# Layer-1 attention score products moved from the Vector engine to GpSimd, with a second product buffer and a new semaphore

A Trainium2 kernel in raw Bass, reviewed for correctness before it was run.

## The reference

~~~python
import numpy as np
import jax
import jax.numpy as jnp
def _softmax(x, axis=-1):
    return jax.nn.softmax(x, axis=axis)
def _gelu(x):
    return jax.nn.gelu(x, approximate=True)
def _silu(x):
    return jax.nn.silu(x)
def _sigmoid(x):
    return jax.nn.sigmoid(x)
def _layernorm(x, axis=-1, eps=1e-05):
    m = jnp.mean(x, axis=axis, keepdims=True)
    v = jnp.var(x, axis=axis, keepdims=True)
    return (x - m) / jnp.sqrt(v + eps)
def _scatter_add(tgt, idx, src, axis=0):
    return tgt.at[idx].add(src)
def _segment_sum(src, seg, n):
    return jax.ops.segment_sum(src, seg, n)
kernel_name = 'mk_flamingo_gated_d1_seqx_r8_921037'
def setup_inputs(seed: int=0):
    np.random.seed(seed)
    _w = jnp.asarray
    def _rec_inputs():
        import jax
        import jax.numpy as jnp
        _rk = jax.random.key(seed)
        x = 0.01048 + 0.1018 * jax.random.normal(jax.random.fold_in(_rk, 1), (4, 256, 256), jnp.float32)
        _lenS = 256 - jax.random.randint(jax.random.fold_in(_rk, 7), (4,), 0, max(1, 256 // 4) + 1, jnp.int32)
        _lenS2 = 256 - jax.random.randint(jax.random.fold_in(_rk, 8), (4,), 0, max(1, 256 // 4) + 1, jnp.int32)
        _ctx_512P = jax.random.normal(jax.random.fold_in(_rk, 11), (4, 16, 64), jnp.float32)
        _ctx_512c = jax.random.dirichlet(jax.random.fold_in(_rk, 511), 0.3 * jnp.ones((16,), jnp.float32), (4, 256))
        _ctx_512t = jnp.einsum('bsk,bkd->bsd', _ctx_512c, _ctx_512P)
        _ctx_512t = _ctx_512t * jax.lax.rsqrt(jnp.mean(jnp.square(_ctx_512t)) + 1e-12) * 0.953939
        ctx_512 = -0.000292821 + 1.00034 * (_ctx_512t + 0.3 * jax.random.normal(jax.random.fold_in(_rk, 611), (4, 256, 64), jnp.float32))
        _g = jax.random.normal(jax.random.fold_in(_rk, 9001), (2, 1), jnp.float32)
        _g = jnp.sign(_g) * jnp.maximum(jnp.abs(_g), 1.0) + (_g == 0) * 1.0
        g_xattn = _g[0]
        g_ffn = _g[1]
        return (x, ctx_512, g_xattn, g_ffn)
    x, ctx_512, g_xattn, g_ffn = _rec_inputs()
    def _L0_xattn_setup():
        import jax, jax.numpy as jnp
        import numpy as np
        LRELU_ALPHA = 0.2
        MASK_VAL = -10000000000.0
        B, N, F_IN = (4, 256, 64)
        H, F_OUT = (8, 32)
        F_HID = H * F_OUT
        def gat_layer(x, adj, W, a_self, a_neigh, b):
            feat = jnp.einsum('nf,hfo->hno', x, W)
            attn_self = jnp.einsum('hno,ho->hn', feat, a_self)
            attn_neigh = jnp.einsum('hno,ho->hn', feat, a_neigh)
            e = attn_self[:, :, None] + attn_neigh[:, None, :]
            e = jax.nn.leaky_relu(e, LRELU_ALPHA)
            e = e + MASK_VAL * (1.0 - adj)[None, :, :]
            alpha = jax.nn.softmax(e, axis=-1)
            out = jnp.einsum('hnm,hmo->hno', alpha, feat) + b[:, None, :]
            out = jnp.transpose(out, (1, 0, 2)).reshape(out.shape[1], -1)
            return jax.nn.elu(out)
        key = jax.random.key(seed)
        ks = jax.random.split(key, 10)
        feats = jax.random.normal(ks[0], (B, N, F_IN), dtype=jnp.float32)
        a = (jax.random.uniform(ks[1], (B, N, N)) < 0.01).astype(jnp.float32)
        adj = jnp.maximum(a, jnp.eye(N, dtype=jnp.float32)[None])
        s0 = 1.0 / np.sqrt(F_IN)
        s1 = 1.0 / np.sqrt(F_HID)
        return {'feats': feats, 'adj': adj, 'W0': jax.random.normal(ks[2], (H, F_IN, F_OUT), dtype=jnp.float32) * s0, 'a_self0': jax.random.normal(ks[3], (H, F_OUT), dtype=jnp.float32) * 0.1, 'a_neigh0': jax.random.normal(ks[4], (H, F_OUT), dtype=jnp.float32) * 0.1, 'b0': jnp.zeros((H, F_OUT), dtype=jnp.float32), 'W1': jax.random.normal(ks[5], (H, F_HID, F_OUT), dtype=jnp.float32) * s1, 'a_self1': jax.random.normal(ks[6], (H, F_OUT), dtype=jnp.float32) * 0.1, 'a_neigh1': jax.random.normal(ks[7], (H, F_OUT), dtype=jnp.float32) * 0.1, 'b1': jnp.zeros((H, F_OUT), dtype=jnp.float32)}
    _L0_xattn_all = _L0_xattn_setup()
    _L0_xattn_in = {k: v for k, v in _L0_xattn_all.items() if k in ('W0', 'a_self0', 'a_neigh0', 'b0', 'W1', 'a_self1', 'a_neigh1', 'b1')}
    del _L0_xattn_all
    def _L0_ffn_setup():
        import jax, jax.numpy as jnp
        import numpy as np
        DIM = 256
        EXPERT_DIM = 128
        N_EXPERTS = 16
        TOPK = 2
        N_SHARED = 1
        B, T = (4, 256)
        key = jax.random.key(seed)
        ks = jax.random.split(key, 9)
        s = 0.02
        return {'x': jax.random.normal(ks[0], (B, T, DIM), jnp.float32), 'router_w': jax.random.normal(ks[1], (N_EXPERTS, DIM), jnp.float32) * s, 'router_bias': jnp.zeros((N_EXPERTS,), jnp.float32), 'Wu': jax.random.normal(ks[2], (N_EXPERTS, DIM, EXPERT_DIM), jnp.float32) * s, 'Wg': jax.random.normal(ks[3], (N_EXPERTS, DIM, EXPERT_DIM), jnp.float32) * s, 'Wd': jax.random.normal(ks[4], (N_EXPERTS, EXPERT_DIM, DIM), jnp.float32) * s, 'Su': jax.random.normal(ks[5], (N_SHARED, DIM, EXPERT_DIM * TOPK), jnp.float32) * s, 'Sg': jax.random.normal(ks[6], (N_SHARED, DIM, EXPERT_DIM * TOPK), jnp.float32) * s, 'Sd': jax.random.normal(ks[7], (N_SHARED, EXPERT_DIM * TOPK, DIM), jnp.float32) * s}
    _L0_ffn_all = _L0_ffn_setup()
    _L0_ffn_in = {k: v for k, v in _L0_ffn_all.items() if k in ('router_w', 'router_bias', 'Wu', 'Wg', 'Wd', 'Su', 'Sg', 'Sd')}
    del _L0_ffn_all
    return {'x': x, 'ctx_512': ctx_512, 'g_xattn': g_xattn, 'g_ffn': g_ffn, 'L0_xattn_W0': _L0_xattn_in['W0'], 'L0_xattn_a_self0': _L0_xattn_in['a_self0'], 'L0_xattn_a_neigh0': _L0_xattn_in['a_neigh0'], 'L0_xattn_b0': _L0_xattn_in['b0'], 'L0_xattn_W1': _L0_xattn_in['W1'], 'L0_xattn_a_self1': _L0_xattn_in['a_self1'], 'L0_xattn_a_neigh1': _L0_xattn_in['a_neigh1'], 'L0_xattn_b1': _L0_xattn_in['b1'], 'L0_ffn_router_w': _L0_ffn_in['router_w'], 'L0_ffn_router_bias': _L0_ffn_in['router_bias'], 'L0_ffn_Wu': _L0_ffn_in['Wu'], 'L0_ffn_Wg': _L0_ffn_in['Wg'], 'L0_ffn_Wd': _L0_ffn_in['Wd'], 'L0_ffn_Su': _L0_ffn_in['Su'], 'L0_ffn_Sg': _L0_ffn_in['Sg'], 'L0_ffn_Sd': _L0_ffn_in['Sd']}
def reference(x, ctx_512, g_xattn, g_ffn, L0_xattn_W0, L0_xattn_a_self0, L0_xattn_a_neigh0, L0_xattn_b0, L0_xattn_W1, L0_xattn_a_self1, L0_xattn_a_neigh1, L0_xattn_b1, L0_ffn_router_w, L0_ffn_router_bias, L0_ffn_Wu, L0_ffn_Wg, L0_ffn_Wd, L0_ffn_Su, L0_ffn_Sg, L0_ffn_Sd):
    import jax
    import jax.numpy as jnp
    def _L0_xattn_ref(feats, adj, W0, a_self0, a_neigh0, b0, W1, a_self1, a_neigh1, b1):
        import jax, jax.numpy as jnp
        import numpy as np
        LRELU_ALPHA = 0.2
        MASK_VAL = -10000000000.0
        B, N, F_IN = (4, 256, 64)
        H, F_OUT = (8, 32)
        F_HID = H * F_OUT
        def gat_layer(x, adj, W, a_self, a_neigh, b):
            feat = jnp.einsum('nf,hfo->hno', x, W)
            attn_self = jnp.einsum('hno,ho->hn', feat, a_self)
            attn_neigh = jnp.einsum('hno,ho->hn', feat, a_neigh)
            e = attn_self[:, :, None] + attn_neigh[:, None, :]
            e = jax.nn.leaky_relu(e, LRELU_ALPHA)
            e = e + MASK_VAL * (1.0 - adj)[None, :, :]
            alpha = jax.nn.softmax(e, axis=-1)
            out = jnp.einsum('hnm,hmo->hno', alpha, feat) + b[:, None, :]
            out = jnp.transpose(out, (1, 0, 2)).reshape(out.shape[1], -1)
            return jax.nn.elu(out)
        def per_graph(x, a):
            h = gat_layer(x, a, W0, a_self0, a_neigh0, b0)
            return gat_layer(h, a, W1, a_self1, a_neigh1, b1)
        return jax.vmap(per_graph)(feats, adj)
    def _L0_ffn_ref(x, router_w, router_bias, Wu, Wg, Wd, Su, Sg, Sd):
        import jax, jax.numpy as jnp
        import numpy as np
        DIM = 256
        EXPERT_DIM = 128
        N_EXPERTS = 16
        TOPK = 2
        N_SHARED = 1
        B, T = (4, 256)
        Bx, Tx, D = x.shape
        flat = x.reshape(Bx * Tx, D)
        logits = flat @ router_w.T
        scores = jax.nn.softmax(logits, axis=-1)
        _, topk_idx = jax.lax.top_k(logits + router_bias, TOPK)
        topk_scores = jnp.take_along_axis(scores, topk_idx, axis=-1)
        topk_scores = topk_scores / topk_scores.sum(-1, keepdims=True)
        combine = jnp.einsum('nk,nke->ne', topk_scores, jax.nn.one_hot(topk_idx, N_EXPERTS, dtype=scores.dtype))
        out = jnp.zeros_like(flat)
        for e in range(N_EXPERTS):
            h = jax.nn.silu(flat @ Wu[e]) * (flat @ Wg[e])
            out = out + combine[:, e:e + 1] * (h @ Wd[e])
        for s in range(N_SHARED):
            out = out + jax.nn.silu(flat @ Su[s]) * (flat @ Sg[s]) @ Sd[s]
        return out.reshape(Bx, Tx, D)
    x = x + jnp.tanh(g_xattn[0]) * _L0_xattn_ref(ctx_512, _layernorm(x, axis=-1), L0_xattn_W0, L0_xattn_a_self0, L0_xattn_a_neigh0, L0_xattn_b0, L0_xattn_W1, L0_xattn_a_self1, L0_xattn_a_neigh1, L0_xattn_b1)
    x = x + jnp.tanh(g_ffn[0]) * _L0_ffn_ref(_layernorm(x, axis=-1), L0_ffn_router_w, L0_ffn_router_bias, L0_ffn_Wu, L0_ffn_Wg, L0_ffn_Wd, L0_ffn_Su, L0_ffn_Sg, L0_ffn_Sd)
    return x
_drawn_inputs = setup_inputs
def setup_inputs(seed=0):
    import zlib
    import numpy as np
    out = dict(_drawn_inputs(seed))
    spreads = {'L0_xattn_b0': (0.0, 0.1), 'L0_xattn_b1': (0.0, 0.1), 'L0_ffn_router_bias': (0.0, 0.8)}
    factors = {'L0_ffn_router_w': 3.919, 'L0_ffn_Wu': 3.734, 'L0_ffn_Wg': 3.658, 'L0_ffn_Wd': 3.674}
    for name, (base, spread) in spreads.items():
        noise = np.random.default_rng([zlib.crc32(name.encode()), seed]).standard_normal(out[name].shape)
        drawn = base * np.exp(spread * noise) if base else spread * noise
        out[name] = jnp.asarray(drawn.astype(out[name].dtype))
    for name, factor in factors.items():
        out[name] = (out[name] * factor).astype(out[name].dtype)
    return out
~~~

## The kernel before

This version passed the check below.

Parts that the change does not touch are left out, as marked.

~~~python
from contextlib import ExitStack
import concourse.bass as bass
from concourse import mybir
F32 = mybir.dt.float32
F32R = mybir.dt.float32r
U32 = mybir.dt.uint32
I32 = mybir.dt.int32
ALU = mybir.AluOpType
ACT = mybir.ActivationFunctionType
AX = mybir.AxisListType
P = 128
HEADS, F_OUT = 8, 32
SLOPE = 0.2
MASK_SCALE = 1.0e10
EPS = 1.0e-5
ROOM = 36.0
EXPERTS, SHARED = 16, 2
STEPS = EXPERTS + SHARED
PAIRS = HEADS // 2
TOP = 2
HALF = P // 2
BOTH, X_SLOTS, Y_SLOTS, R_SLOTS, W_SLOTS, W_AHEAD = 6, 9, 4, 8, 6, 2
UNITS = ((0, 0), (1, 0), (2, 0), (3, 0), (0, 1), (1, 1), (2, 1), (3, 1))
MASK_SLOT = {0: 1, 1: 2, 2: 3}
SLOT = {u: k for k, u in enumerate(UNITS)}
GROUPS = 4
def flamingo_block(nc, x, ctx_t, gates, w0, w1, a_self, a_neigh, b0, b1, router_t, router_bias,
                   wu, wg, su, sg, wd, sd, out):
    B, N, D = x.shape
    T = N // P
    C = D // P
    HF = HEADS * F_OUT
    HO = F_OUT + 1
    F_IN = ctx_t.shape[1]
    LAYERS = 2
    NU = len(UNITS)
    TOKENS = B * N
    TILES = (TOKENS * TOP // HALF + EXPERTS) // 2
    TOGETHER = [(0,)] + [(j, j + 1) for j in range(1, TILES - 1, 2)] + [(TILES - 1,)]
    SHARED_STEPS = SHARED * B
    EARLY, BEGUN = SHARED_STEPS // 2, SHARED_STEPS - SHARED
    RW = D + 2
    x_rows = nc.dram_tensor("x_rows", [EXPERTS * TOKENS + P, RW], F32)
    y_tok = nc.dram_tensor("y_tok", [Y_SLOTS * P + TOP * TOKENS, D], F32)
# ... lines 45 to 47 left out
    with ExitStack() as ctx:
        def sb(name, shape, dt=F32):
            return ctx.enter_context(nc.sbuf_tensor(name, shape, dt))
        def psum(name, shape):
            return ctx.enter_context(nc.psum_tensor(name, shape, F32))
        def sem(name):
            return ctx.enter_context(nc.semaphore(name))
# ... lines 55 to 74 left out
        of_top = sb("of_top", [P, 1])
        w_raw = [sb("w0_raw", [F_IN + 1, 1, HF]), sb("w1_raw", [P, C, HF])]
        b1_bc = sb("b1_bc", [P, HF])
        w_rows = [sb("w0_rows", [F_IN + 1, 1, P]), sb("w1_rows", [P, C, P])]
        w_score = sb("w_score", [P, C, HEADS])
        w_prod = sb("w_prod", [P, C, HF])
        a_all = sb("a_all", [P, 2 * LAYERS, HF])
        a_bc = [[a_all[:, 2 * i + n, :] for n in range(2)] for i in range(LAYERS)]
        gate_raw = sb("gate_raw", [P, 2])
        gate = sb("gate", [P, 2])
# ... lines 85 to 110 left out
        t_nat = sb("t_nat", [P, 2, C, 3, HEADS])
        feat_raw = sb("feat_raw", [P, C, HF])
        feat = sb("feat", [P, 2, C, HEADS, HO])
        prob = sb("prob", [P, 4, C, N])
        pv_t = sb("pv_t", [P, PAIRS, N])
        inv_sum = sb("inv_sum", [P, T, HEADS])
        z = sb("z", [P, T, HF])
        earlier_f = z[:, 0, 0:P]
        att = sb("att", [P, T, HF])
        h1_t = sb("h1_t", [P, 2, C, N])
        n_var = sb("n_var", [P, B, T])
# ... lines 122 to 152 left out
        th, hid_out = a_all[:, 0:2], a_all[:, 2:4]
        hid = w_prod
        x_in = sb("x_in", [P, X_SLOTS, RW])
        xt = sb("xt", [P, 2, C, P])
        up_now = sb("up_now", [P, W_SLOTS, 2, C * P])
        down_now = sb("down_now", [P, W_SLOTS, D])
        th_r, hid_r = (mask[:, i, :].rearrange("p (b q) -> p b q", b=2) for i in range(2))
        h_r, ht_r = (x_less[:, i, :].rearrange("p (b q) -> p b q", b=2) for i in range(2))
        y_sb = pv_t
        y_got = [t[:].rearrange("p a c n -> p (a c n)").rearrange("p (g k f) -> p g k f", g=2, k=TOP)[:, i]
                 for t in (prob, mask_t) for i in range(2)]
        ps_edge = [psum(f"ps_edge{i}", [P, 2, N]) for i in range(2)]
        ps_rows = psum("ps_rows", [P, 2, N])
        ps_own = ps_rows[:, 1, 0:1]
        ps_feat = psum("ps_feat", [P, C, HF])
        ps_pv = psum("ps_pv", [P, PAIRS, N])
        ps_nat = psum("ps_nat", [P, T, 512])
        ps_mix = ps_nat[:, 0, :]
        ps_route = ps_feat[:].rearrange("p c f -> p (c f)")
        ps_ranks = [ps_rows[:, 0, 0:T * EXPERTS].rearrange("p (t e) -> p t e", t=T)] * (B - 1)
        ps_ranks.append(ps_nat[:, 1, P:P + (T + 1) * EXPERTS].rearrange("p (t e) -> p t e", t=T + 1))
        ps_acc = [ps_pv[:, T * i:T * (i + 1)] for i in range(2)]
        ps_xt = [ps_nat[:, 0, 0:N].rearrange("p (c q) -> p c q", c=C), ps_nat[:, 1, 0:N].rearrange("p (c q) -> p c q", c=C)]
        ps_ht = [ps_rows[:, 0, 0:P], ps_feat[:, 0, 0:P]]
        ps_y = [ps_pv[:, 0, :], ps_pv[:, 2, :]]
        x_landed = [sem(f"x{a}_landed") for a in range(B)]
        ctx_landed = [sem(f"ctx{a}_landed") for a in range(B)]
        gates_landed = sem("gates_landed")
        gat_landed = [sem(f"gat{i}_landed") for i in range(LAYERS)]
        router_landed = sem("router_landed")
        up_landed, down_landed = sem("up_landed"), sem("down_landed")
        out_stored = sem("out_stored")
        pool_const, const_ready = sem("pool_const"), sem("const_ready")
        gate_ready = sem("gate_ready")
        gat_ready, masks_ready, sel_ready = sem("gat_ready"), sem("masks_ready"), sem("sel_ready")
        router_const, zeros_ready, zeroed = sem("router_const"), sem("zeros_ready"), sem("zeroed")
        dve_step, pool_step = sem("dve_step"), sem("pool_step")
        m_var_ready, x_max_ready, m_scale_ready = sem("m_var_ready"), sem("x_max_ready"), sem("m_scale_ready")
        less_ready = sem("less_ready")
        mask_ready, mask_turned, mask_t_ready = sem("mask_ready"), sem("mask_turned"), sem("mask_t_ready")
        xg_ready = sem("xg_ready")
        rows_ready, feat_ps, row_max_ready, row_terms = (sem("rows_ready"), sem("feat_ps"),
                                                         sem("row_max_ready"), sem("row_terms"))
        own_max_ready = sem("own_max_ready")
        rows_exp, rows_r_ready, rows_t_ready = sem("rows_exp"), sem("rows_r_ready"), sem("rows_t_ready")
        rows_q_ready, t_ps, t_nat_ready = sem("rows_q_ready"), sem("t_ps"), sem("t_nat_ready")
        t_bias_ready = sem("t_bias_ready")
        raw_ready, weight_ready, feat_ready = sem("raw_ready"), sem("weight_ready"), sem("feat_ready")
        pv_zeroed, edge_ready, p_done, pv_done = (sem("pv_zeroed"), sem("edge_ready"), sem("p_done"),
                                                  sem("pv_done"))
        pv_out, pv_turned = [sem(f"pv_out{i}") for i in range(2)], sem("pv_turned")
        elu_exp = sem("elu_exp")
        half_z, half_exp, half_elu, half_sum = sem("half_z"), sem("half_exp"), sem("half_elu"), sem("half_sum")
        z_done, elu_act, elu_sum, z_turned, h1_ready = (sem("z_done"), sem("elu_act"), sem("elu_sum"),
                                                        sem("z_turned"), sem("h1_ready"))
        last_shift = sem("last_shift")
        x2_ready, n_var_ready, n_rstd_ready = sem("x2_ready"), sem("n_var_ready"), sem("n_rstd_ready")
        xhat_ready, xhat_turned, xhat_copied = sem("xhat_ready"), sem("xhat_turned"), sem("xhat_copied")
        x_t_ready = sem("x_t_ready")
        logits_ready, rexp_in, rexp_out = sem("logits_ready"), sem("rexp_in"), sem("rexp_out")
        rows_named, weighed_ready = sem("rows_named"), sem("weighed_ready")
        hot_ready, logits_read = sem("hot_ready"), sem("logits_read")
        ranks_ready, pos_ready = sem("ranks_ready"), sem("pos_ready")
        scattered = [sem(f"scattered{a}") for a in range(B)]
        table_ready = sem("table_ready")
        table_turned, table_i_ready = sem("table_turned"), sem("table_i_ready")
# ... lines 219 to 231 left out
        W = B * C * N
        clears = ((EXPERTS * TOKENS + P) * RW + P * W - 1) // (P * W)
        def unit(k):
            return UNITS[k] if 0 <= k < NU else (None, None)
        def graph_after(k, layer):
            a, i = unit(k)
            return a if i == layer else None
        @block.sync
        def _(sp):
            def load_graph(a):
                sp.dma_start(x_res[:, a], x_view[a]).then_inc(x_landed[a], 16)
                sp.dma_start(xc_t[0:F_IN, a, :], ctx_t[a]).then_inc(ctx_landed[a], 16)
            sp.dma_start(w_raw[0][0:F_IN], w0.rearrange("(c p) n -> p c n", p=F_IN)).then_inc(gat_landed[0], 16)
            sp.dma_start(a_bc[0][0][0:F_IN], a_self[0].partition_broadcast(F_IN)).then_inc(gat_landed[0], 16)
            sp.dma_start(xc_t[0:F_IN, 0, :], ctx_t[0]).then_inc(ctx_landed[0], 16)
            load_graph(1)
            sp.dma_start(gate_raw[:], gates.partition_broadcast(P)).then_inc(gates_landed, 16)
            load_graph(2)
            sp.dma_start(w_raw[1][:], w1.rearrange("(c p) n -> p c n", p=P)).then_inc(gat_landed[1], 16)
            sp.dma_start(a_bc[1][0], a_self[1].partition_broadcast(P)).then_inc(gat_landed[1], 16)
            sp.dma_start(a_bc[1][1], a_neigh[1].partition_broadcast(P)).then_inc(gat_landed[1], 16)
            sp.dma_start(b1_bc[:], b1.partition_broadcast(P)).then_inc(gat_landed[1], 16)
            load_graph(3)
            sp.dma_start(rt_raw[:], router_t.rearrange("(c p) e -> p c e", p=P)).then_inc(router_landed, 16)
# ... lines 256 to 276 left out
            def load_tile(j):
# ... lines 278 to 280 left out
                if j >= X_SLOTS:
                    sp.wait_ge(y_row_ready, j - X_SLOTS + 1)
                    sp.wait_ge(y_ready, j - X_SLOTS + 1)
                for i in range(1 if j < BOTH else 2):
                    sp.dma_start(x_in[HALF * i:HALF * (i + 1), j % X_SLOTS, :],
                                 x_rows[bass.ds(x_of[i][j], HALF), :]
# ... lines 287 to 297 left out
            for g in range(B - 1):
                if g == 1:
                    sp.wait_ge(one_added, TOP)
                else:
                    sp.wait_ge(rows_out, 1 + g // 2)
                sp.dma_start(out_view[g], x_res[:, g]).then_inc(out_stored, 16)
# ... lines 304 to 308 left out
        def _(pool):
            steps = [0]
            def link(ins):
                ins.then_inc(pool_step, 1)
                steps[0] += 1
# ... lines 314 to 319 left out
            pool.memset(minus_half[:], -0.5).then_inc(const_ready, 1)
            pool.memset(ones[:].bitcast(F32), 1.0).then_inc(const_ready, 1)
            pool.wait_ge(pool_const, 5)
            pool.affine_select(out=ident[:], in_=ident[:], compare_op=ALU.not_equal, fill=1.0, base=0,
                               pattern=[[-1, P]], channel_multiplier=1).then_inc(const_ready, 1)
            pool.affine_select(out=pick[:, 0:3], in_=pick[:, 0:3], compare_op=ALU.not_equal, fill=1.0, base=-8,
                               pattern=[[-1, 3], [-4, 2], [-32, GROUPS]], channel_multiplier=1
                               ).then_inc(const_ready, 1)
            pool.affine_select(out=pick[:, 3:5], in_=pick[:, 3:5], compare_op=ALU.not_equal, fill=1.0, base=0,
                               pattern=[[-1, 2], [-4, 2], [-32, GROUPS]], channel_multiplier=1
                               ).then_inc(const_ready, 1)
            both = shift[:].rearrange("p (g q) -> p g q", g=GROUPS)[:, :, 0:16].rearrange("p g (u q) -> p g u q", u=2)
            pool.affine_select(out=both, in_=both, compare_op=ALU.not_equal, fill=1.0, base=0,
                               pattern=[[-32, GROUPS], [0, 2], [-1, 8]], channel_multiplier=1
                               ).then_inc(const_ready, 1)
            pool.iota(expert_id[:], pattern=[[1, EXPERTS]], base=0, channel_multiplier=0,
                      allow_small_or_imprecise_dtypes=True).then_inc(const_ready, 1)
            pool.memset(x_t[:], 0.0).then_inc(zeros_ready, 1)
            pool.wait_ge(const_ready, 8)
            def mask_scale(a):
                pool.wait_ge(x_landed[a], 16)
                if a:
                    pool.wait_ge(x_max_ready, a)
                    pool.wait_ge(mask_ready, a)
                    for t in range(T):
                        pool.tensor_scalar(x_less[:, t], x_res[:, a, t], x_max[:, a, t:t + 1], None, ALU.subtract)
                pool.wait_ge(m_var_ready, a + 1)
                link(pool.tensor_tensor(m_rstd[:, a], m_var[:, a], minus_half[:], ALU.pow))
                pool.tensor_scalar(m_scale[:, a], m_rstd[:, a], MASK_SCALE, None, ALU.mult
                                   ).then_inc(m_scale_ready, 1)
            def rows_split(k):
                pool.wait_ge(rows_exp, k + 1)
                if k >= 2:
                    pool.wait_ge(edge_ready, PAIRS * (k - 1))
                pool.tensor_tensor(rows_r[:, k % 2], rows_q[:], rows_h[:].bitcast(F32), ALU.subtract
                                   ).then_inc(rows_r_ready, 1)
            def scale_features(k):
                i = UNITS[k][1]
                pool.wait_ge(raw_ready, k + 1)
                raw = feat_raw[:].rearrange("p c (h o) -> p c h o", h=HEADS)
                if i == 1:
                    pool.wait_ge(gat_landed[1], 64)
                    link(pool.tensor_tensor(feat_raw[:], feat_raw[:],
                                            b1_bc[:].unsqueeze(1).to_broadcast([P, C, HF]), ALU.add))
                pool.wait_ge(weight_ready, k + 1)
                if k >= 2:
                    pool.wait_ge(pv_done, PAIRS * (k - 1))
                weight = feat[:, k % 2, :, :, F_OUT:HO]
                pool.tensor_tensor(feat[:, k % 2, :, :, 0:F_OUT], raw,
                                   weight.to_broadcast([P, C, HEADS, F_OUT]), ALU.mult
                                   ).then_inc(feat_ready, 1)
            def norm_rstd(a):
                pool.wait_ge(n_var_ready, a + 1)
                if a == B - 1:
                    pool.tensor_tensor(n_rstd[:, a], n_var[:, a], minus_half[:], ALU.pow).then_inc(n_rstd_ready, 1)
                    return
                link(pool.tensor_tensor(n_rstd[:, a], n_var[:, a], minus_half[:], ALU.pow))
                for t in range(T):
                    last = pool.tensor_scalar(n_shift[:, a, t:t + 1], meanvar[:, t, 0:1], n_rstd[:, a, t:t + 1],
                                              -1.0, ALU.mult, ALU.mult)
                last.then_inc(n_rstd_ready, 1)
            def name_rows(a):
# ... lines 382 to 403 left out
                pool.wait_ge(pos_ready, a + 1)
                pool.wait_ge(xhat_copied, a + 1)
                pool.wait_ge(weighed_ready, a + 1)
                pool.wait_ge(rows_named, a + 1)
                if a == 0:
                    pool.wait_ge(zeroed, 16 * clears)
                for t in ts:
                    for k in range(TOP):
                        pool.indirect_dma_start(
                            x_rows[:], bass.IndirectOffsetOnAxis(pos[:, a, k, t:t + 1], 0), rows_of[a][:, k, t, :], None
                        ).then_inc(scattered[a], 16)
            def send(j):
                pool.wait_ge(y_row_ready, j + 1)
                pool.wait_ge(y_ready, j + 1)
                pool.indirect_dma_start(
                    y_tok[:], bass.IndirectOffsetOnAxis(y_row[:, j % R_SLOTS:j % R_SLOTS + 1], 0),
                    y_sb[:, j % Y_SLOTS, :], None).then_inc(y_sent[j % Y_SLOTS], 16)
            def bring_one():
                g = 1
                for k in range(TOP):
                    pool.wait_ge(y_landed[g][k], 16)
                    if k == 0:
                        pool.wait_ge(base_ready, g + 1)
                    else:
                        pool.wait_ge(one_added, 1)
                    pool.tensor_tensor(x_res[:, g].rearrange("p t d -> p (t d)"), y_got[g][:, k],
                                       x_res[:, g].rearrange("p t d -> p (t d)"), ALU.add).then_inc(one_added, 1)
            mask_scale(0)
            router_constants()
            rows_split(0)
            scale_features(0)
            mask_scale(1)
            for a in range(2):
                name_rows(a)
            for k in range(NU):
                if graph_after(k - 2, 1) is not None:
                    norm_rstd(graph_after(k - 2, 1))
                if k + 1 < NU:
                    rows_split(k + 1)
                if k + 2 < B:
                    mask_scale(k + 2)
                if k + 1 < NU:
                    scale_features(k + 1)
                else:
                    scatter(0)
            norm_rstd(2)
            name_rows(2)
            name_rows(3)
            scatter(1)
            norm_rstd(3)
            scatter(2)
            scatter(3)
            for j in range(TILES):
                send(j)
            bring_one()
        @block.scalar
        def _(act):
            def row_exps(k):
                act.wait_ge(own_max_ready, k + 1)
                act.activation(t_over[:], ps_own, ACT.Relu, bias=row_max[:, 0:1]).then_inc(row_terms, 1)
                act.activation(own[:], ps_own, ACT.Copy, scale=of_s[:, 0:1]).then_inc(row_terms, 1)
                act.wait_ge(row_terms, 3 * k + 1)
                act.activation(top[:], row_max[:], ACT.Identity, bias=t_over[:, 0:1], scale=SLOPE / (1.0 - SLOPE)
# ... lines 467 to 505 left out
            def elu(k):
# ... lines 507 to 510 left out
                if k - turned:
                    act.wait_ge(x2_ready, k - turned)
                act.activation(att[:], z[:], ACT.Exp).then_inc(elu_exp, 1)
                act.wait_ge(elu_exp, k + 1)
                act.activation(z[:], z[:], ACT.Relu).then_inc(elu_act, 1)
            def last_elu():
                act.wait_ge(x2_ready, B - 1)
                for t in range(T):
                    act.wait_ge(half_z, t + 1)
                    act.activation(att[:, t], z[:, t], ACT.Exp).then_inc(half_exp, 1)
                    act.wait_ge(half_exp, t + 1)
                    act.activation(z[:, t], z[:, t], ACT.Relu).then_inc(half_elu, 1)
# ... lines 523 to 528 left out
            def mask_exp(a):
                act.wait_ge(m_scale_ready, a + 1)
                if a:
                    act.wait_ge(mask_turned, a)
                else:
                    act.wait_ge(less_ready, 1)
                for t in range(T):
# ... lines 536 to 628 left out
            def tile_y(j):
# ... lines 630 to 632 left out
                act.activation(y_sb[:, j % Y_SLOTS], ps_y[j % 2], ACT.Copy,
                               scale=x_in[:, j % X_SLOTS, D + 1:D + 2]).then_inc(y_ready, 1)
            act.dma_start(a_bc[0][1][0:F_IN], a_neigh[0].partition_broadcast(F_IN)).then_inc(gat_landed[0], 16)
            act.dma_start(w_raw[0][F_IN:F_IN + 1, 0, :], b0.partition_broadcast(1)).then_inc(gat_landed[0], 16)
            act.dma_start(x_res[:, 0], x_view[0]).then_inc(x_landed[0], 16)
            act.wait_ge(masks_ready, 1)
            act.activation(sel_row[:], of_head[:].unsqueeze(2).to_broadcast([P, HEADS, P]), ACT.Copy
                           ).then_inc(sel_ready, 1)
            row_exps(0)
# ... lines 642 to 711 left out
            for g in range(2, len(TOGETHER) + 1):
                if g < len(TOGETHER) - 1:
                    for j in TOGETHER[g - 1]:
                        tile_ht(j)
                    for i, j in enumerate(TOGETHER[g]):
                        tile_tanh(j)
                        if i < len(TOGETHER[g + 1]):
                            tile_xt(TOGETHER[g + 1][i])
                else:
                    if g < len(TOGETHER):
                        tile_tanh(TOGETHER[g][0])
# ... lines 723 to 733 left out
        def _(dve):
# ... lines 735 to 738 left out
            def settle():
                dve.wait_ge(dve_step, marks[0])
            def link(ins):
                mark(ins)
                settle()
            def row_masks():
                dve.wait_ge(const_ready, 8)
                mark(dve.tensor_reduce(kind[:], pick[:], AX.X, ALU.add))
                mark(dve.tensor_tensor(of_head[:], pick[:, 3, :], pick[:, 4, :], ALU.add))
                mark(dve.memset(t_room[:], ROOM))
                settle()
                mark(dve.tensor_tensor(of_own[:], kind[:, 3:4], kind[:, 4:5], ALU.add))
                mark(dve.tensor_tensor(of_top[:], kind[:, 1:2], kind[:, 2:3], ALU.add))
                mark(dve.tensor_tensor(of_s[:], kind[:, 0:1], kind[:, 1:2], ALU.subtract))
                mark(dve.scalar_tensor_tensor(t_scale[:], kind[:, 1:2], -1.0 / (1.0 - SLOPE), kind[:, 0:1],
                                              ALU.mult, ALU.add))
                settle()
                mark(dve.tensor_tensor(of_s[:], of_s[:], of_own[:], ALU.add))
                link(dve.tensor_tensor(t_scale[:], t_scale[:], of_own[:], ALU.subtract))
                dve.scalar_tensor_tensor(t_scale[:], kind[:, 2:3], -SLOPE / (1.0 - SLOPE), t_scale[:],
                                         ALU.mult, ALU.add).then_inc(masks_ready, 1)
            def gat_weights(i, sides=(0, 1)):
                K, c = w_raw[i].shape[0], w_raw[i].shape[1]
                if i == 0:
                    K = F_IN
                if 0 in sides:
                    if i == 1:
                        mark(dve.memset(w_rows[i][:], 0.0))
                    dve.wait_ge(gat_landed[i], 64)
                if i == 0:
                    both = w_raw[0][0:K].to_broadcast([K, 2, HF])
                    link(dve.tensor_tensor(w_prod[0:K], both, a_all[0:K, 0:2, :], ALU.mult))
                    link(dve.tensor_reduce(w_score[0:K], w_prod[0:K].rearrange("p c (h o) -> p c h o", h=HEADS),
                                           AX.X, ALU.add))
                prod = w_prod[0:K, 0:c, :]
                for side in sides:
                    a = a_bc[i][side]
                    if i == 1:
                        link(dve.tensor_tensor(prod, w_raw[i][0:K],
                                               a[0:K, :].unsqueeze(1).to_broadcast([K, c, HF]), ALU.mult))
                        link(dve.tensor_reduce(w_score[0:K, 0:c], prod.rearrange("p c (h o) -> p c h o", h=HEADS),
                                               AX.X, ALU.add))
                    for cc in range(c):
                        to = w_rows[i][0:K, cc, :].rearrange("p (g q) -> p g q", g=GROUPS)[:, :, 8 * side:8 * side + 8]
                        of = w_score[0:K, side if i == 0 else cc, :].rearrange("p (v g) -> p g v", v=2)
                        last = dve.tensor_scalar(to.rearrange("p g (v r) -> p g v r", v=2),
                                                 of.unsqueeze(3).to_broadcast([K, GROUPS, 2, 4]),
                                                 1.0 - SLOPE, None, ALU.mult)
                        if side == 0 or cc < c - 1:
                            mark(last)
                if 1 in sides:
                    last.then_inc(gat_ready, 1)
            def moments(src, of_var, ready):
                for t in range(T):
                    mark(dve.bn_stats(stats[:, t, :], src[:, t, :]))
                settle()
                for t in range(T):
                    mark(dve.bn_aggr(meanvar[:, t, :], stats[:, t, :]))
                settle()
                dve.scalar_tensor_tensor(of_var, meanvar[:, :, 1], EPS, meanvar[:, :, 1], ALU.add, ALU.max).then_inc(ready, 1)
            def mask_stats(a):
                dve.wait_ge(x_landed[a], 16)
                dve.tensor_reduce(x_max[:, a], x_res[:, a], AX.X, ALU.max).then_inc(x_max_ready, 1)
                moments(x_res[:, a], m_var[:, a], m_var_ready)
            def first_mask():
                link(dve.tensor_reduce(x_max[:, 0], x_res[:, 0], AX.X, ALU.max))
                for t in range(T):
                    last = dve.tensor_scalar(x_less[:, t], x_res[:, 0, t], x_max[:, 0, t:t + 1], None, ALU.subtract)
                last.then_inc(less_ready, 1)
            def row_maxima(k):
# ... lines 809 to 818 left out
            def edge(k, h):
# ... lines 820 to 827 left out
                for c in range(C):
                    last = dve.scalar_tensor_tensor(prob[:, n % 4, c, :], ps_edge[n // 2 % 2][:, h % 2, :],
                                                    t_nat[:, k % 2, c, 0, h:h + 1], mask_t[:, a, c, :],
                                                    ALU.max, ALU.mult)
                last.then_inc(p_done, 1)
            def normalise(k):
                dve.wait_ge(pv_turned, k + 1)
                pv = ps_nat[:].rearrange("p t (h o) -> p t h o", h=HEADS)
                link(dve.reciprocal(inv_sum[:].unsqueeze(3), pv[:, :, :, F_OUT:HO]))
                if k:
                    dve.wait_ge(elu_sum, k)
                dve.tensor_tensor(z[:].rearrange("p t (h o) -> p t h o", h=HEADS), pv[:, :, :, 0:F_OUT],
                                  inv_sum[:].unsqueeze(3).to_broadcast([P, T, HEADS, F_OUT]), ALU.mult
                                  ).then_inc(z_done, 1)
            def add_elu(k):
                a, i = UNITS[k]
                dve.wait_ge(elu_act, k + 1)
                dve.scalar_tensor_tensor(att[:], att[:], 1.0, z[:], ALU.min, ALU.add).then_inc(elu_sum, 1)
                if i == 1:
                    dve.wait_ge(elu_sum, k + 1)
                    dve.wait_ge(xg_ready, a + 1)
                    dve.scalar_tensor_tensor(x_res[:, a], att[:], gate[:, 0:1], x_res[:, a],
                                             ALU.mult, ALU.add).then_inc(x2_ready, 1)
            def last_normalise():
                dve.wait_ge(pv_turned, NU)
                pv = ps_nat[:].rearrange("p t (h o) -> p t h o", h=HEADS)
                link(dve.reciprocal(inv_sum[:].unsqueeze(3), pv[:, :, :, F_OUT:HO]))
                dve.wait_ge(elu_sum, NU - 1)
                for t in range(T):
                    last = dve.tensor_tensor(z[:, t].rearrange("p (h o) -> p h o", h=HEADS), pv[:, t, :, 0:F_OUT],
                                             inv_sum[:, t].unsqueeze(2).to_broadcast([P, HEADS, F_OUT]), ALU.mult)
                    last.then_inc(half_z, 1)
            def last_sums():
# ... lines 861 to 863 left out
                for t in range(T):
                    dve.wait_ge(half_elu, t + 1)
                    link(dve.scalar_tensor_tensor(att[:, t], att[:, t], 1.0, z[:, t], ALU.min, ALU.add))
                    dve.scalar_tensor_tensor(x_res[:, a, t], att[:, t], gate[:, 0:1], x_res[:, a, t],
                                             ALU.mult, ALU.add).then_inc(half_sum, 1)
                    dve.wait_ge(half_sum, t + 1)
                    mark(dve.bn_stats(stats[:, t, :], x_res[:, a, t, :]))
# ... lines 871 to 881 left out
            def top_two_in(a):
# ... lines 883 to 887 left out
                dve.tensor_reduce(less_max[:], logits, AX.X, ALU.max, negate=True).then_inc(rexp_in, 1)
                dve.tensor_tensor(biased[:], logits, rbias[:].unsqueeze(1).to_broadcast([P, T, EXPERTS]),
                                  ALU.add).then_inc(logits_read, 1)
            def top_two(a):
# ... lines 892 to 898 left out
            def hot(a):
                dve.tensor_tensor(
                    onehot[:, a], expert_id[:].unsqueeze(1).unsqueeze(1).to_broadcast([P, TOP, T, EXPERTS]),
                    top_at[:, :, 0:TOP].rearrange("p t k -> p k t").unsqueeze(3).to_broadcast(
                        [P, TOP, T, EXPERTS]), ALU.is_equal).then_inc(hot_ready, 1)
            def weigh(a):
# ... lines 905 to 909 left out
                dve.wait_ge(hot_ready, a + 1)
                link(dve.tensor_tensor(weighed[:], onehot[:, a].bitcast(F32),
                                       r_exp[:].unsqueeze(1).to_broadcast([P, TOP, T, EXPERTS]), ALU.mult))
                link(dve.tensor_reduce(r_top[:], weighed[:], AX.X, ALU.add))
                link(dve.tensor_tensor(r_sum[:], r_top[:, 0], r_top[:, 1], ALU.add))
                link(dve.reciprocal(r_inv[:], r_sum[:]))
                dve.scalar_tensor_tensor(rows_of[a][:, :, :, D + 1], r_top[:], half_gate[:, 0:1],
                                         r_inv[:].unsqueeze(1).to_broadcast([P, TOP, T]), ALU.mult, ALU.mult
                                         ).then_inc(weighed_ready, 1)
            def positions(a):
                dve.wait_ge(ranks_ready, a + 1)
                link(dve.tensor_tensor(placed[:], onehot[:, a].bitcast(F32),
                                       ps_ranks[a][:, 0:T].unsqueeze(1).to_broadcast([P, TOP, T, EXPERTS]), ALU.mult))
                with nc.allow_low_precision("a row's number is whole and fits"):
                    dve.tensor_reduce(pos[:, a], placed[:], AX.X, ALU.add).then_inc(pos_ready, 1)
            def tables():
                F = TOKENS // HALF
                counts = ps_ranks[B - 1][:, T]
                link(dve.tensor_tensor(begun, counts.unsqueeze(2).to_broadcast([P, EXPERTS, F]),
                                       fills[:], ALU.is_gt))
                link(dve.tensor_reduce(n_tiles[:], begun, AX.X, ALU.add))
                link(dve.tensor_tensor(cum_e, upto[:],
                                       n_tiles[:].unsqueeze(1).to_broadcast([P, EXPERTS, EXPERTS]), ALU.mult))
                link(dve.tensor_reduce(cum[:], cum_e, AX.X, ALU.add))
                link(dve.tensor_scalar(whole[:], cum[:], tile_no[:, 0:1], None, ALU.is_le))
                mark(dve.tensor_reduce(table[:, 0:1], whole[:], AX.X, ALU.add))
                link(dve.tensor_tensor(past[:], whole[:], n_tiles[:], ALU.mult))
                link(dve.tensor_reduce(n_past[:], past[:], AX.X, ALU.add))
                link(dve.scalar_tensor_tensor(off_row[:], n_past[:], -float(HALF), tile_row[:], ALU.mult, ALU.add))
                link(dve.scalar_tensor_tensor(table[:, 1:2], table[:, 0:1], float(TOKENS), off_row[:],
                                              ALU.mult, ALU.add))
                mark(dve.tensor_scalar(table[:, 1:2], table[:, 1:2], float(EXPERTS * TOKENS), None, ALU.min))
                dve.tensor_scalar(table[:, 0:1], table[:, 0:1], float(EXPERTS - 1), None, ALU.min
# ... lines 943 to 961 left out
            def shared_step(s):
                u, gt = ps_edge[s % 2][:, 0, :], ps_edge[s % 2][:, 1, :]
                dve.wait_ge(tanh_done, s + 1)
                dve.scalar_tensor_tensor(hid[:, s % 2], th[:, s % 2], 1.0, u, ALU.add, ALU.mult).then_inc(q_done, 1)
                dve.wait_ge(q_done, s + 1)
                if s >= 2:
                    dve.wait_ge(down_done, s - 1)
                dve.scalar_tensor_tensor(hid_out[:, s % 2], hid[:, s % 2], half_gate[:, 0:1], gt, ALU.mult, ALU.mult
                                         ).then_inc(ug_read, 1)
            def base(g, ts=range(T)):
# ... lines 972 to 987 left out
            def tile_hid(j):
# ... lines 989 to 993 left out
                if j >= 2:
                    dve.wait_ge(ht_done, j - 1)
                dve.tensor_tensor(h_r[:, j % 2], hid_r[:, j % 2], gt, ALU.mult).then_inc(h_done, 1)
            def bring(g, k, ts=range(T)):
                dve.wait_ge(y_landed[g][k], 16)
# ... lines 999 to 1120 left out
        def _(pe):
# ... lines 1122 to 1142 left out
            def rows(k):
                a, i = UNITS[k]
                pe.wait_ge(gat_ready, i + 1)
                if i == 0:
                    pe.wait_ge(ctx_landed[a], 16)
# ... lines 1148 to 1171 left out
            def spread_t(k):
                pe.wait_ge(rows_q_ready, k + 1)
                take(1, t_nat_ready, k + 1)
                W = 3 * HEADS
# ... lines 1176 to 1237 left out
            def prior(a, of, begins=True):
                to = ps_ranks[a]
                W = to.shape[1]
# ... lines 1241 to 1256 left out
            def ranks(a):
                to = ps_ranks[a]
                W = to.shape[1]
# ... lines 1260 to 1472 left out
def kernel(**inputs):
# ... lines 1474 to 1506 left out
    for name, v in laid.items():
        v = _np.ascontiguousarray(v)
        arrays[f"in_{name}"] = v
        args.append(nc.dram_tensor(f"in_{name}", v.shape, _mybir.dt.from_np(v.dtype), kind="ExternalInput").ap())
    args.append(nc.dram_tensor("out", a["x"].shape, _mybir.dt.from_np(a["x"].dtype), kind="ExternalOutput").ap())
# ... lines 1512 to 1514 left out
~~~

## The change

The second GAT layer folds its weight matrix with `a_self` and `a_neigh` to obtain score rows. The two elementwise products for this are moved off the busy Vector engine and onto GpSimd, which has slack in the prelude. Side 0 goes into `w_prod` and side 1 into `att`, which is idle before the first ELU, so GpSimd need not wait for the first reduction to finish. The Vector engine keeps the reductions and the scaled copies, and waits on `prod_ready` for each side.

~~~diff
--- before.py
+++ after.py
@@ -184,8 +184,9 @@
         out_stored = sem("out_stored")
         pool_const, const_ready = sem("pool_const"), sem("const_ready")
         gate_ready = sem("gate_ready")
         gat_ready, masks_ready, sel_ready = sem("gat_ready"), sem("masks_ready"), sem("sel_ready")
+        prod_ready = sem("prod_ready")
         router_const, zeros_ready, zeroed = sem("router_const"), sem("zeros_ready"), sem("zeroed")
         dve_step, pool_step = sem("dve_step"), sem("pool_step")
         m_var_ready, x_max_ready, m_scale_ready = sem("m_var_ready"), sem("x_max_ready"), sem("m_scale_ready")
         less_ready = sem("less_ready")
@@ -346,8 +347,15 @@
                 pool.wait_ge(m_var_ready, a + 1)
                 link(pool.tensor_tensor(m_rstd[:, a], m_var[:, a], minus_half[:], ALU.pow))
                 pool.tensor_scalar(m_scale[:, a], m_rstd[:, a], MASK_SCALE, None, ALU.mult
                                    ).then_inc(m_scale_ready, 1)
+            def score_product(side):
+                if side == 0:
+                    pool.wait_ge(gat_landed[1], 64)
+                    pool.wait_ge(gat_ready, 1)
+                to = w_prod if side == 0 else att
+                pool.tensor_tensor(to[:], w_raw[1][:], a_bc[1][side].unsqueeze(1).to_broadcast([P, C, HF]), ALU.mult
+                                   ).then_inc(prod_ready, 1)
             def rows_split(k):
                 pool.wait_ge(rows_exp, k + 1)
                 if k >= 2:
                     pool.wait_ge(edge_ready, PAIRS * (k - 1))
@@ -430,10 +438,12 @@
                                        x_res[:, g].rearrange("p t d -> p (t d)"), ALU.add).then_inc(one_added, 1)
             mask_scale(0)
             router_constants()
             rows_split(0)
+            score_product(0)
             scale_features(0)
             mask_scale(1)
+            score_product(1)
             for a in range(2):
                 name_rows(a)
             for k in range(NU):
                 if graph_after(k - 2, 1) is not None:
@@ -769,14 +779,12 @@
                     both = w_raw[0][0:K].to_broadcast([K, 2, HF])
                     link(dve.tensor_tensor(w_prod[0:K], both, a_all[0:K, 0:2, :], ALU.mult))
                     link(dve.tensor_reduce(w_score[0:K], w_prod[0:K].rearrange("p c (h o) -> p c h o", h=HEADS),
                                            AX.X, ALU.add))
-                prod = w_prod[0:K, 0:c, :]
                 for side in sides:
-                    a = a_bc[i][side]
                     if i == 1:
-                        link(dve.tensor_tensor(prod, w_raw[i][0:K],
-                                               a[0:K, :].unsqueeze(1).to_broadcast([K, c, HF]), ALU.mult))
+                        prod = w_prod if side == 0 else att
+                        dve.wait_ge(prod_ready, side + 1)
                         link(dve.tensor_reduce(w_score[0:K, 0:c], prod.rearrange("p c (h o) -> p c h o", h=HEADS),
                                                AX.X, ALU.add))
                     for cc in range(c):
                         to = w_rows[i][0:K, cc, :].rearrange("p (g q) -> p g q", g=GROUPS)[:, :, 8 * side:8 * side + 8]
~~~

## The check

The check is the build for the chip, then a run in the instruction-level simulator with its race detector on. The run must end, and the outputs must be finite and agree with the reference within bounds. The ways it can end:

A. it passes
B. a data race: two accesses to the same memory (SBUF, PSUM or DRAM) that nothing orders, a PSUM bank conflict among them
C. a semaphore race: a wait that different increments can meet, or an increment or clear that is not ordered with a wait and can change what the wait sees
D. deadlock or hang: instructions wait on each other for ever, whether the build finds the cycle, the simulator stops, or the run times out
E. NaN or inf turns up in an output or on the way
F. wrong values: finite, but they differ from the reference by more than the check allows
G. a read of memory that was never written or still holds another tile's data, or an access out of bounds
H. the build refuses the kernel: no space, an operand or instruction that the hardware rules do not allow, or a check of the builder such as low-precision accumulation
I. the chip stops the program with an error

## The review, before the run

**Inputs of the products.** `score_product(0)` waits `gat_landed[1], 64`. Exactly four DMAs of 16 increment that semaphore (`w1`, two `a_bc[1]`, `b1_bc`), so 64 is the full count. Side 1 follows in GpSimd program order. `a_all[:, 2:4]` later becomes `hid_out`, which the Vector engine writes. It consumes both products through `prod_ready` first, so that reuse is ordered.

**`w_prod`.** Layer 0 writes and reduces it on the Vector engine, both under `link`. `gat_ready` then rises on the last `tensor_scalar` of `gat_weights(0)`. GpSimd waits `gat_ready, 1` before overwriting, which closes the write-after-read. The later alias `hid` is written by the Vector engine after its own linked reduction.

**`att`.** The shape is `[P, T, HF]` with T = C = 2, so it holds `[P, C, HF]` exactly. Its first ordinary writer is `elu(0)` on ScalarE, presumably held by `z_done`. The chain is GpSimd write, `prod_ready` 2, linked reduction, `normalise(0)`, `z_done`, Exp. It holds only if the side-1 call precedes `normalise(0)` on the Vector engine. The call sites are not shown. Choosing `att` and placing the product before GpSimd's unit loop both suggest that it does.

**`prod_ready`.** GpSimd makes two increments, in order. The Vector engine waits for 1 and then 2. There is one producer, so no wait is ambiguous.

**`w_score` and the settles that disappeared.** The removed `link(dve.tensor_tensor(prod, ...))` also settled everything marked before it.
- The `memset` of `w_rows[1]` is still settled by the linked reduction, before the `tensor_scalar` writes.
- `gat_weights(0)` reads of `w_score` against the side-0 reduction are ordered through `gat_ready`, GpSimd and `prod_ready` 1.
- Side-0 `tensor_scalar` reads against the side-1 reduction are marked but no longer settled inside this function.

The last pair matters. `elu` waits `elu_exp` between Exp reading `z` and Relu overwriting it, so the author treats a same-engine write-after-read as needing a wait. `prod_ready` 2 alone does not cover it. It is covered if the Vector engine runs anything with a settle between the two side calls. It is also covered if `mask_stats(1)` follows the side-0 call, because GpSimd's `mask_scale(1)` waits `m_var_ready, 2` before `score_product(1)`. The `sides` argument exists so that the calls can be split. `moments` inside `mask_stats` settles twice, and GpSimd's order (`scale_features(0)`, `mask_scale(1)`, `score_product(1)`) fits that interleaving.

**Deadlock.** `prod_ready` 1 needs `rows_split(0)`, hence `rows_exp` 1 and the Vector engine's `row_maxima(0)`. `prod_ready` 2 needs `raw_ready` 1, `weight_ready` 1, `x_max_ready` 1, `mask_ready` 1 and `m_var_ready` 2. The Vector engine must issue its contributions before the respective side calls. GpSimd's new waits (`gat_landed[1]`, `gat_ready` 1) depend only on early loads and layer-0 weights. No cycle is visible, though the hidden order decides this too.

**Operands.** Both product operands are SBUF fp32 tensors, which is legal on GpSimd. The broadcast `a_bc[1][side].unsqueeze(1).to_broadcast([P, C, HF])` matches the removed form with K = 128 and c = 2. `prod.rearrange` is now called on a tensor rather than on a slice. Elsewhere the code writes `[:]` first, so the build depends on the handle offering that method.

**Numerics and initialisation.** The fp32 multiplication is unchanged, and every element that the reduction reads is written by the product.

**Least trusted place:** reuse of `w_score` between sides 0 and 1 now that the settling product is gone. Next is `att` before the first ELU. The split calls and the mirrored GpSimd order make a covering settle more likely than not.

A 0.50, B 0.26, C 0.01, D 0.09, E 0.01, F 0.03, G 0.01, H 0.08, I 0.01

Forecast: A

## The result

The version failed with a data race.

~~~text
RaceCondition: Single-core race (core 0)
WRITE(w_score) without proper synchronization with prior op READ(w_score) which is DVE instruction #51, but this WRITE is only synchronized with DVE instructions through #50.
Prior Instruction I-1609 : DVE TensorScalarPtr wait:S[dve_step]>=28 out=[dt.float32@w1_rows_set:[[256, 128], [32, 4], [1, 8]]] in=[dt.float32@w_score_set:[[16, 128], [1, 4], [4, 2], [0, 4]], 0.8] op0=AluOpType.mult reverse0=False op1=AluOpType.bypass reverse1=False apply_transpose=False is_tensor_scalar_addr=False is_scalar_tensor_tensor=False is_tensor_tensor_scan=False negate_second_output=False  update:S[dve_step]++1
Current Instruction I-1620 : DVE TensorReduce wait:S[prod_ready]>=2 out=[dt.float32@w_score_set:[[16, 128], [1, 16]]] in=[dt.float32@att_set:[[512, 128], [32, 16], [1, 32]]] op=AluOpType.add axis=AxisListType.X  update:S[dve_step]++1
~~~

## The repair

A later version passed the same check. Against the failing version:

~~~diff
--- before.py
+++ after.py
@@ -778,18 +778,19 @@
                 if i == 0:
                     both = w_raw[0][0:K].to_broadcast([K, 2, HF])
                     link(dve.tensor_tensor(w_prod[0:K], both, a_all[0:K, 0:2, :], ALU.mult))
                     link(dve.tensor_reduce(w_score[0:K], w_prod[0:K].rearrange("p c (h o) -> p c h o", h=HEADS),
                                            AX.X, ALU.add))
                 for side in sides:
                     if i == 1:
                         prod = w_prod if side == 0 else att
                         dve.wait_ge(prod_ready, side + 1)
+                        settle()
                         link(dve.tensor_reduce(w_score[0:K, 0:c], prod.rearrange("p c (h o) -> p c h o", h=HEADS),
                                                AX.X, ALU.add))
                     for cc in range(c):
                         to = w_rows[i][0:K, cc, :].rearrange("p (g q) -> p g q", g=GROUPS)[:, :, 8 * side:8 * side + 8]
                         of = w_score[0:K, side if i == 0 else cc, :].rearrange("p (v g) -> p g v", v=2)
                         last = dve.tensor_scalar(to.rearrange("p g (v r) -> p g v r", v=2),
                                                  of.unsqueeze(3).to_broadcast([K, GROUPS, 2, 4]),
                                                  1.0 - SLOPE, None, ALU.mult)
                         if side == 0 or cc < c - 1:
~~~

## Why

**The fault.** For layer 1, `w_score` is used once for each side. The side-0 reduction fills it, two `dve.tensor_scalar` instructions (cc = 0 and 1) read it into `w_rows[1]`, and the side-1 reduction then overwrites it. Before the change, the side-1 trip began with `link(dve.tensor_tensor(prod, ...))`. `link` is `mark` followed by `settle()`, and `settle()` is `dve.wait_ge(dve_step, marks[0])`. The side-0 readers had been counted by `if side == 0 or cc < c - 1: mark(last)`, so that wait covered them before the side-1 reduction could start.

The change deletes this product and replaces it with `dve.wait_ge(prod_ready, side + 1)`. The new wait orders the reduction after GpSimd's product. It says nothing about the side-0 readers, because no Vector engine increment that GpSimd's waits up to `score_product(1)` cover came at or after them.

**How the message arises.** The prior instruction writes `w1_rows_set`, reads `w_score_set` and carries `wait:S[dve_step]>=28`, so it is a side-0 `tensor_scalar`. Being ordered only through #50 fits #50 as the side-0 reduction, whose `link` produced the wait for 28, and #51 as the cc = 0 reader. That numbering is inferred, since the access pattern's offset is not printed.

The current instruction is the side-1 `TensorReduce`. It reads `att_set`, waits only `S[prod_ready]>=2`, and writes all 16 columns of `w_score_set`, including the 8 that #51 reads. GpSimd's chain into `prod_ready` 2 carries no knowledge of #51. No settle that covered #51 ran between the two instructions, or the checker would have counted it.

**The repair.** The one added line is `settle()`, after `dve.wait_ge(prod_ready, side + 1)` and before the reduction.
- On side 1 it waits for `marks[0]`, which includes both side-0 readers. If they follow the count of 28 directly, they raise `dve_step` to 29 and 30, and the wait is for at least 30.
- The reduction therefore cannot write `w_score` before both readers have completed. This is a real ordering edge that restores what the deleted `link` gave, not a silenced check.
- On side 0 the same line is not needed for this fault. The run got past the side-0 reduction without a report.

The GpSimd products, the `att` buffer, the `prod_ready` counts and the `prod.rearrange` on a tensor are unchanged in the version that passed, so none of them had to change for the check to pass.

**Not settled.** The gap from I-1609 to I-1620 is wider than one call with `sides=(0, 1)` would leave, which points to two calls, but the evidence does not show where those calls stand. It does show that no covering settle stood between them.

## On a chip

Nothing shown establishes harm on a chip. The Trainium skill's "VectorE: DVE Perf Modes" measures stale data for a read after a write on the same engine, while this is a write after a read. The queue is in order and the reader is short, so an overwrite before the read looks unlikely, but the page also says that an instruction which is not held can start before the pipe has emptied, and the code alone gives no guarantee.

## The review in hindsight

The review found the exact pair: "Side-0 `tensor_scalar` reads against the side-1 reduction are marked but no longer settled inside this function." It also named `w_score` reuse as its least trusted place and said that `prod_ready` 2 alone does not cover it. It still forecast A at 0.50, with B at 0.26.

The step that went wrong is "The split calls and the mirrored GpSimd order make a covering settle more likely than not." It assumed that a call site left out above would supply the missing wait, and the review cannot be blamed for not seeing that site. The printed code allowed the guess, through the tests on `sides`, but did not establish it, however. The signature `sides=(0, 1)` lets both sides run back to back. Nothing in GpSimd's order forces `mask_stats(1)` after the side-0 call: if it runs earlier, `m_var_ready` 2 can be met before the side-0 readers run and says nothing about them.

With the only visible edge deleted by the diff and no visible replacement, the race was the better forecast.

## What to carry to other kernels

When an instruction followed by a general wait is removed or moved to another engine, list everything that wait ordered, not only its own output. Here the `link` on a product also protected the readers of `w_score` from the next trip's overwrite. A semaphore from the new producer orders that product and what the waits leading up to it cover; it protects the consumer's own earlier reads only if one of those waits covers them, so follow each reused buffer from its last reader to its next writer, on the same engine too. If the only visible edge is gone, do not count on code out of view to replace it.
